# A change to a kernel

A Trainium2 kernel in raw Bass. Each change is traced through the code before it is run; then its result is given, and at the end why.

## The inputs

The reference program's inputs, by name, type and shape:

~~~text
x: float32 [64, 64, 128]
ctx_1024: float32 [64, 64, 128]
mask_Bx1x1xS2_bf1: bool [64, 1, 1, 64]
g_xattn: float32 [2]
g_ffn: float32 [2]
L0_xattn_Wq: float32 [128, 128]
L0_xattn_bq: float32 [128]
L0_xattn_Wqa: float32 [128, 16]
L0_xattn_bqa: float32 [16]
L0_xattn_Wk: float32 [128, 128]
L0_xattn_bk: float32 [128]
L0_xattn_Wka: float32 [128, 16]
L0_xattn_bka: float32 [16]
L0_xattn_Wv: float32 [128, 128]
L0_xattn_bv: float32 [128]
L0_xattn_Wt: float32 [128, 128]
L0_xattn_bt: float32 [128]
L0_xattn_Wp: float32 [128, 128]
L0_xattn_bp: float32 [128]
L0_ffn_W_router: float32 [128, 8]
L0_ffn_b_router: float32 [8]
L0_ffn_W1: float32 [8, 128, 512]
L0_ffn_b1: float32 [8, 512]
L0_ffn_W2: float32 [8, 512, 128]
L0_ffn_b2: float32 [8, 128]
L1_xattn_Wq: float32 [128, 128]
L1_xattn_Wk: float32 [128, 128]
L1_xattn_Wv: float32 [128, 128]
L1_xattn_Wo: float32 [128, 128]
L1_ffn_router_w: float32 [8, 128]
L1_ffn_w1: float32 [8, 128, 512]
L1_ffn_w2: float32 [8, 512, 128]
~~~

## The kernel

This version passes the check below. Parts that the changes do not touch are left out, as marked.

~~~python
from contextlib import ExitStack
import concourse.bass as bass
from concourse import mybir
ALU = mybir.AluOpType
ACT = mybir.ActivationFunctionType
F32 = mybir.dt.float32
F16 = mybir.dt.float16
U32 = mybir.dt.uint32
I32 = mybir.dt.int32
U8 = mybir.dt.uint8
AX = mybir.AxisListType.X
ds = bass.ds
P = 128
D = 128
SEQ = 64
NB = 64
NTOK = NB * SEQ
NT = NTOK // P
CT_TILES = 4
CHUNK = CT_TILES * P
NC = NTOK // CHUNK
NP = NC // 2
CB = CHUNK // SEQ
H, DH = 16, 8
HP = H // 2
HG = 4
E, FF, TOPK = 8, 512, 2
FC = FF // P
SLOTS = NTOK * TOPK
# ... lines 30 to 40 left out
QK_PARTS = ((0, 1, 0), (0, 0, 1))
QK_ROWS = 3 * HG * DH
QK_SCALE = (float(DH) ** -0.5, 1.0)
# ... lines 44 to 50 left out
def build(nc, A, out, until=99):
    ctx = ExitStack()
    with ctx:
# ... lines 54 to 57 left out
        xs = [nc.dram_tensor(f"xs{l}", [XS_ROWS, ROW16], F16).ap() for l in range(2)]
        ys = [nc.dram_tensor(f"ys{l}", [Y_ROWS, D], F32).ap() for l in range(2)]
        qk_dram = [nc.dram_tensor(n, [NC, QK_ROWS, HG, CHUNK], F16).ap() for n in ("q_parts", "k_parts")]
        nmax_dram = nc.dram_tensor("max_rows", [2, HG, HG, HG * CHUNK], F16).ap()
        mask_dram = nc.dram_tensor("mask_row", [NT, P], F16).ap()
        X = sb("X", [P, NT, D])
        XN = sb("XN", [P, NT, D])
        W = sb("W", [P, 11, D])
        wq, wqT, wk, wkT, wv, wtT, wp, wq1T, wk1T, wv1T, wo1T = (W[:, i, :] for i in range(11))
# ... lines 67 to 76 left out
        ident16 = sb("ident16", [P, P], F16)
        tri16 = sb("tri16", [P, P], F16)
        ones16 = sb("ones16", [P, P], F16)
# ... lines 80 to 85 left out
        id_tok = sb("id_tok", [P, NT, TOPK], U32)
# ... lines 87 to 96 left out
        lg = sb("lg", [P, NT, E])
        rtmp = sb("rtmp", [P, 3, 2 * CT_TILES, E])
        rmax = sb("rmax", [P, 4, NT])
        oh = sb("oh", [P, TOPK, NT, E])
        sel16 = sb("sel16", [P, NT, E], F16)
        cum16 = sb("cum16", [P, E], F16)
# ... lines 103 to 106 left out
        wgt = sb("wgt", [P, NT, TOPK])
        adr = sb("adr", [P, TOPK, NT])
        adr_i = sb("adr_i", [P, TOPK, NT], U32)
        pack = sb("pack", [P, 2, CT_TILES, TOPK, ROW16], F16)
        turn = sb("turn", [1, XS_LEAD])
        zrow = sb("zrow", [P, ROW16], F16)
        rxt = sb("rxt", [P, CHUNK])
# ... lines 114 to 131 left out
        mask16 = sb("mask16", [NT, P], F16)
        mask_bias = sb("mask_bias", [P, NT])
        w1h = sb("w1h", [P, E * FF], F16)
        w1l = sb("w1l", [P, E * FF], F16)
# ... lines 136 to 138 left out
        def at(kb, shape, dt=F32):
            size = {F32: 4, U32: 4, F16: 2}[dt]
            n = 1
            for s in shape:
                n *= s
            a = int(kb * 256)
            assert a + n * size // 4 <= WORK // 4, (kb, shape)
            v = work[:, a:a + n * size // 4]
            if dt is not F32:
                v = v.bitcast(dt)
            names = "abcdef"[:len(shape)]
            if len(shape) > 1:
                v = v.rearrange(f"p ({' '.join(names)}) -> p {' '.join(names)}",
                                **{k: s for k, s in zip(names[1:], shape[1:])})
            return v
        ctT = at(52, [NTOK])
        xnT = at(36, [NTOK])
# ... lines 156 to 175 left out
        ssum = at(84.85, [16])
        srec = at(84.95, [16])
        uT = at(85.5, [2, CHUNK])
        w1raw = at(90, [2, FF])
        padt = at(94, [E, 2, ROW16], F16)
        b2b = at(104, [E * D])
        xin = at(0, [XS_LEAD, 2, ROW16], F16)
# ... lines 183 to 189 stand in the diff
        p16 = at(40, [2, 2, 1024], F16)
        q3 = at(32, [2, HG, CHUNK], F16)
        k3 = w2[:, 0:3 * HG * CHUNK // 2].bitcast(F16).rearrange("p (u r n) -> p u r n", u=3, r=HG)
        rmaxq = at(48, [2, CT_TILES, H])
        nmax = at(48.5, [CT_TILES * H])
        nmax16 = at(48.75, [2, CT_TILES * H], F16)
        nmaxT = at(49, [P], F16)
        orec = at(49.25, [32])
        onorm = at(49.5, [2, HP * 2 * DH])
# ... lines 199 to 205 stand in the diff
        PF = PS[:, :, :].rearrange("p b n -> p (b n)")
        def banks(b, n):
            return PF[:, b * 512:b * 512 + n]
        w_in = sem("w_in")
        x_in = [sem(f"x_in{c}") for c in range(NC)]
        pool_step = sem("pool_step")
        consts = sem("consts")
# ... lines 213 to 224 left out
        rt = [{k: sem(f"r{l}_{k}") for k in ("xn", "xT", "xT_sb", "logits", "lg", "mask", "rank",
                                             "rank_read", "ranked", "count", "packed")} for l in range(2)]
# ... lines 227 to 239 left out
        before = [0, rounds[0]]
        y_in = [sem(f"y_in{u}") for u in range(2)]
        x_ff = [sem(f"x_ff{l}") for l in range(2)]
        xn3, x3t_ps, x3t_sb = sem("xn3"), sem("x3t_ps"), sem("x3t_sb")
        qk_ps, qk_hi, qk_lo = sem("qk_ps"), sem("qk_hi"), sem("qk_lo")
        qk_out = [sem(f"qk_out{u}") for u in range(2)]
        mask_rows, mask_T, mask_sb, mask_out = (sem(f"mask_{k}") for k in ("rows", "T", "sb", "out"))
        blank = sem("blank")
# ... lines 248 to 252 left out
        v9_ps, v9_sb, v9_lo = sem("v9_ps"), sem("v9_sb"), sem("v9_lo")
# ... lines 254 to 263 left out
        def expert_tiles(engine, l, step):
            for q in range(XS_LEAD):
                step(0, q)
            with engine.Fori(1, TILES[l] // XS_LEAD) as i:
                for q in range(XS_LEAD):
                    step(i, q)
        def tiles(c):
            return slice(c * CT_TILES, (c + 1) * CT_TILES)
        def cols(c):
            return slice(c * CHUNK, (c + 1) * CHUNK)
        def pair(p):
            return slice(2 * p * CT_TILES, (2 * p + 2) * CT_TILES)
        def slots(l, c):
            return tiles(c if l == 0 else c % 4)
# ... lines 278 to 285 stand in the diff
            return k if rest == 0 and 0 <= k < NC else None
        def pair_at(g, lead):
            k, rest = divmod(g - lead, 2 * CT_TILES)
            return k if rest == 0 and 0 <= k < NP else None
        @block.gpsimd
        def _(pool):
            n = [0]
# ... lines 293 to 322 left out
            g.iota(id_tok[:], [[TOPK * P, NT], [1, TOPK]], base=0, channel_multiplier=TOPK)
# ... lines 324 to 338 left out
            def scatter(l, c, parts=range(CT_TILES)):
                pool.wait_ge(rt[l]["packed"], c + 1)
                pool.wait_ge(rt[l]["ranked"], c // 2 + 1)
                for s in parts:
                    for k in range(TOPK):
# ... lines 344 to 346 left out
            def experts(l):
                def step(i, q):
                    pool.wait_ge(ff["yrow"][q % 2], (i + before[l]) * (XS_LEAD // 2) + q // 2 + 1)
                    g.tensor_tensor(turn[:, q:q + 1], lane[0:1, :], lane[0:1, :], ALU.mult).then_inc(ff["turn"][0], 1)
                    for u in range(2):
                        g.indirect_dma_start(
                            ys[l], bass.IndirectOffsetOnAxis(xin[:, q, u, :].bitcast(U32)[:, D:D + 1], 0),
                            yrow[:, q, u, :], None).then_inc(ff["stored"][q], 16)
                expert_tiles(pool, l, step)
            for c in range(NC):
                scatter(0, c)
            experts(0)
# ... lines 359 to 379 stand in the diff
            for u in range(2):
                pool.wait_ge(scat[1][u], 16 * CT_TILES * TOPK * (NC // 2))
            for q in range(E - 1):
                g.indirect_dma_start(fixs[:, q, :], None, xs[1][0:FIX0, :],
                                     bass.IndirectOffsetOnAxis(fixadr_i[:, q:q + 1], 0)).then_inc(fix_read, 16)
            experts(1)
# ... lines 386 to 389 left out
        def y_rows(l, c):
            return ys[l][c * CHUNK * TOPK:(c + 1) * CHUNK * TOPK, :].rearrange("(s p k) d -> p s (k d)", p=P, k=TOPK)
# ... lines 392 to 395 left out
        def _(sp):
            for c in range(NC):
# ... lines 398 to 433 left out
            for u in range(2):
                sp.wait_ge(scat[0][u], 16 * CT_TILES * TOPK * (NC // 2))
            def experts(l):
                def step(i, q):
                    wait(sp, ff["stored"][q], (i + before[l]) * STORED)
                    load_rows(sp, l, i * XS_LEAD + q, q)
                expert_tiles(sp, l, step)
                for q in range(XS_LEAD):
                    sp.wait_ge(ff["stored"][q], STORED * (before[l] + rounds[l]))
            def y_load(l, c):
                if c >= 2:
                    sp.wait_ge(x_ff[l], c - 1)
                sp.dma_start(yc[:, c % 2, :, :, :].rearrange("p s k d -> p s (k d)"), y_rows(l, c)).then_inc(y_in[c % 2], 16)
            def store(c):
                sp.wait_ge(x_ff[1], c + 1)
                t = slice(c * CT_TILES, (c + 1) * CT_TILES)
                sp.dma_start(out_rows[:, t, :], X[:, t, :]).then_inc(stored, 16)
            experts(0)
            y_load(0, 0)
# ... lines 453 to 476 stand in the diff
                    sp.wait_ge(st_ps, CT_TILES * (c - 2))
                sp.dma_start(k3[0:QK_ROWS, c % 3, :, :], qk_dram[1][c]).then_inc(qk_in[u], 16)
                sp.dma_start(q3[0:QK_ROWS, u, :, :], qk_dram[0][c]).then_inc(qk_in[u], 16)
                blocks(kmask, 1, c, qk_in[u])
                row = mask_dram[tiles(c), :].rearrange("s p -> (s p)").unsqueeze(0).unsqueeze(1)
                sp.dma_start(kmask[96:97, u, :, :, :].rearrange("o j r n -> o (j r) n"),
# ... lines 483 to 488 stand in the diff
            def load_max(c):
                sp.wait_ge(nT_sb, c + 1)
                if c >= 1:
                    sp.wait_ge(n_in, 16 * c)
                for term in range(2):
                    diag = nmax_dram[term].rearrange("j b n -> (j b) n")[0:HG * HG:HG + 1, :]
                    sp.dma_start(diag, nmaxT[64 * term:64 * term + 64, :]).then_inc(n_out, 16)
                if c >= 2:
                    sp.wait_ge(st_ps, CT_TILES * (c - 1))
                sp.wait_ge(n_out, 32 * (c + 1))
                sp.dma_start(qmask[96:104, c % 2, :, :, :].rearrange("p j r n -> p j (r n)"),
                             nmax_dram.rearrange("t j b n -> (t j) b n")).then_inc(n_in, 16)
            def w1_load(e):
# ... lines 502 to 509 stand in the diff
                if c + 2 < NC:
                    load(c + 2)
                w1_load(c)
            sp.wait_ge(st_ps, NT)
            sp.wait_ge(w1_lo[1], E)
            sp.dma_start(w2[:].rearrange("p (e c d) -> p e c d", e=E, c=FC),
# ... lines 516 to 520 left out
            for u in range(2):
                sp.wait_ge(scat[1][u], 16 * CT_TILES * TOPK * (NC // 2))
            experts(1)
            for c in range(NC):
                y_load(1, c)
                if c >= 1:
                    store(c - 1)
            store(NC - 1)
            sp.wait_ge(stored, 16 * NC)
        @block.tensor
        def _(pe):
            t = nc.tensor
            def mm(o, lhsT, rhs, start=True, stop=True):
                return t.matmul(o, lhsT, rhs, start=start, stop=stop, skip_group_check=True)
# ... lines 535 to 537 left out
            mm(PS[:, 4, 0:H], wqT, wa[:, 0, :])
            mm(PS[:, 4, D:2 * D], wtT, wp)
            mm(PS[:, 4, 2 * D:3 * D], wqT, wp)
            mm(PS[0:1, 5, 0:D], btq[:, 0:1], wp)
            mm(PS[:, 5, D:D + 1], wa32[:, 0, :, :].rearrange("p j h -> p (j h)"), bcol[:, 0:1]).then_inc(fold_ps, 1)
            def q_logits(c):
# ... lines 544 to 546 left out
                mm(PS[j:j + 32, 6 + c // 4, :], wqqa, xnT[:, cols(c)]).then_inc(soft["logits"], 1)
            for c in range(NC):
# ... lines 549 to 562 left out
            q_logits(NC - 1)
            def pooled(r, src, w):
# ... lines 565 to 569 left out
                for T in range(NT):
                    ins = mm(PF[:, 1024 + T * 32:1024 + (T + 1) * 32], src[:, T, :],
# ... lines 572 to 574 left out
                for i in range(2):
                    ins = mm(PS[:, 4 + i, :], w, xp[:, i * 512:(i + 1) * 512])
                ins.then_inc(soft["projected"], 1)
            pe.wait_ge(c_done, NC)
            pooled(0, XN, wq)
            pe.wait_ge(gsem["moving"], 1)
            for i in range(2):
                mm(PS[:, 2 + i, :], wkT, gp.rearrange("p b h -> p (b h)")[:, i * 512:(i + 1) * 512])
            pqv = pq.rearrange("p (a j b) -> p a j b", a=2, j=4)
            for j in range(4):
                ins = mm(PS[32 * j:32 * j + 32, 0, 0:16], wka_bk, pqv[:, :, j, :])
            ins.then_inc(gsem["ps"], 1)
            pe.wait_ge(gsem["sb"], 1)
            for b in range(NB):
                c, bb = b // CB, b % CB
                j = 32 * (c % 4)
                ins = mm(PS[j:j + 32, 6 + c // 4, bb * SEQ:(bb + 1) * SEQ], g32[:, b, :], ctT[:, b * SEQ:(b + 1) * SEQ])
            ins.then_inc(soft["logits"], 1)
            pooled(1, ctx_tok, wk)
            def values(c):
                pe.wait_ge(*((u_done, c - 1) if c >= 2 else (soft["head_prod"], 2)))
                mm(PS[:, 4 + c % 2, :], wv, ctT[:, cols(c)]).then_inc(v_ps, 1)
            def attended(c):
# ... lines 598 to 600 left out
                for s in range(CT_TILES):
                    o = PS[:, c % 2, s * D:(s + 1) * D]
                    T = c * CT_TILES + s
                    mm(o, uT[:, c % 2, s * P:(s + 1) * P], wtp, stop=False)
                    mm(o, xnT[:, T * P:(T + 1) * P], wqp, start=False, stop=False)
                    ins = mm(o, onesrow[:], crow[0:1, :], start=False)
                ins.then_inc(att_ps, 1)
            def route_transposed(l, c):
                pe.wait_ge(rt[l]["xn"], c + 1)
                if c >= 1:
                    pe.wait_ge(rt[l]["xT_sb"], c)
                for s in range(CT_TILES):
                    ins = t.transpose(PS[:, BANK_XT[l], s * P:(s + 1) * P], XN[:, slots(l, c).start + s, :], ident[:])
                ins.then_inc(rt[l]["xT"], 1)
            def route_logits(l, c):
                pe.wait_ge(rt[l]["xT_sb"], c + 1)
                if c >= 1:
                    pe.wait_ge(rt[l]["lg"], c)
                for s in range(CT_TILES):
                    ins = mm(PS[:, BANK_LG[l], LG0 + s * E:LG0 + (s + 1) * E], rxt[:, s * P:(s + 1) * P], wr[:, l, :])
                ins.then_inc(rt[l]["logits"], 1)
            def route_rank(l, p):
                pe.wait_ge(rt[l]["mask"], p + 1)
                if p >= 1:
                    pe.wait_ge(rt[l]["rank_read"], p)
                    pe.wait_ge(rt[l]["count"], p)
                t0 = pair(p).start
                for s in range(2 * CT_TILES):
                    o = PS[:, BANK_RANK[l], RANK0 + s * E:RANK0 + (s + 1) * E]
                    mm(o, ones16[:], cum16[:], stop=False)
                    for b in range(s):
                        mm(o, ones16[:], sel16[:, t0 + b, :], start=False, stop=False)
                    ins = mm(o, tri16[:], sel16[:, t0 + s, :], start=False)
                ins.then_inc(rt[l]["rank"], 1)
            def route_total(l):
                pe.wait_ge(rt[l]["count"], NP)
                mm(PS[:, BANK_RANK[l], TOTAL0:TOTAL0 + E], ones16[:], cum16[:]).then_inc(total, 1)
            for p in range(NP + 1):
# ... lines 639 to 644 left out
                if p >= 1:
                    route_rank(0, p - 1)
                for c in (2 * p, 2 * p + 1):
                    if p < NP:
                        route_transposed(0, c)
                        route_logits(0, c)
            route_total(0)
            def experts(l):
# ... lines 653 to 657 left out
                def gather(i, q):
# ... lines 659 to 661 left out
                    o = PS[:, v, 0:TILE].bitcast(F16).rearrange("p (h u n) -> p h u n", h=2, u=2)
# ... lines 663 to 666 left out
                def up(i, q, e):
# ... lines 668 to 670 left out
                    for c in range(FC):
                        o = PF[:, (2 + 2 * v) * 512 + c * TILE:(2 + 2 * v) * 512 + (c + 1) * TILE]
                        for k, (w, h) in enumerate(((w1h, 0), (w1h, 1), (w1l, 0))):
                            ins = mm(o, w[:, ds(e * FF + c * P, P)], xgT[:, v, h, :], start=k == 0, stop=k == 2)
                    ins.then_inc(f["up"][v], 1)
                def down(i, q, e):
# ... lines 677 to 679 left out
                    for u in range(2):
                        for c in range(FC):
                            ins = mm(PS[:, 6 + v, u * D:(u + 1) * D], hid[:, v, c, u * P:(u + 1) * P],
# ... lines 683 to 686 left out
                def round_(i, first, last):
                    for q in range(XS_LEAD):
                        if q < XS_LEAD - 1:
                            gather(i, q + 1)
                        elif not last:
# ... lines 692 to 695 left out
                        elif not first:
# ... lines 697 to 706 left out
                return
            pe.wait_ge(mask_rows, 1)
            t.transpose(PS[:, 4, 0:NT], mask_f[:], ident[0:NT, 0:NT]).then_inc(mask_T, 1)
            for c in range(NC):
                pe.wait_ge(xn3, c + 1)
                if c >= 2:
                    pe.wait_ge(x3t_sb, c - 1)
# ... lines 714 to 724 stand in the diff
                    pe.wait_ge(qk_in[c % 2], 16 * QK_LOADS * (c // 2 + 1))
                if T >= 1:
                    pe.wait_ge(s_max, T)
                for b in range(2):
                    q_ = slice(s * P + b * SEQ, s * P + (b + 1) * SEQ)
                    for r in range(HG):
                        ins = mm(PF[b * SEQ:(b + 1) * SEQ, r * 256:(r + 1) * 256], q3[0:97, c % 2, r, q_],
                                 kmask[0:97, c % 2, :, r, q_])
                ins.then_inc(s_ps, 1)
            def scores_by_key(T):
# ... lines 735 to 740 left out
                for b in range(2):
                    q_ = slice(s * P + b * SEQ, s * P + (b + 1) * SEQ)
                    for r in range(HG):
                        ins = mm(PF[b * SEQ:(b + 1) * SEQ, 1024 + r * 256:1024 + (r + 1) * 256],
                                 k3[0:104, c % 3, r, q_], qmask[0:104, c % 2, :, r, q_])
                ins.then_inc(st_ps, 1)
            def weigh(T):
                c, s = T // CT_TILES, T % CT_TILES
                pe.wait_ge(p_lo, T + 1)
                if s == 0:
                    pe.wait_ge(v9_lo, c + 1)
                if T >= 1:
                    pe.wait_ge(o_norm, T)
                for hp in range(HP):
                    for k, (h, v) in enumerate(((0, v9h), (0, v9l), (1, v9h))):
                        ins = mm(PS[:, 4, hp * 36:(hp + 1) * 36], p16[:, T % 2, h, hp * P:(hp + 1) * P],
# ... lines 757 to 766 left out
            def project_heads(T):
# ... lines 768 to 770 left out
                mm(PS[:, 6, 0:D], oT[:, T % 2, :], wo1T).then_inc(o_ps, 1)
            pe.wait_ge(mask_sb, 1)
            for g in range(G0, G1):
                if 0 <= g < NT:
                    scores_by_key(g)
                if 0 <= g + LEAD < NT:
                    scores(g + LEAD)
                if 0 <= g - 2 < NT:
                    weigh(g - 2)
                if 0 <= g - 3 < NT:
# ... lines 781 to 797 stand in the diff
                if k is not None:
                    pe.wait_ge(nT_sb, k + 1)
                    for s in range(CT_TILES):
# ... lines 801 to 819 stand in the diff
        def _(act):
            a = nc.scalar
            act.wait_ge(w_in, 16 * NW)
            a.activation(gt[:], g4[:], ACT.Tanh).then_inc(gates, 1)
            for c in range(NC):
                act.wait_ge(xt_ps, c + 1)
                a.activation(xnT[:, cols(c)], PS[:, c % 2, :], ACT.Copy).then_inc(xt_done, 1)
                act.wait_ge(c_ps, c + 1)
                a.activation(ctT[:, cols(c)], PS[:, 2 + c % 2, :], ACT.Copy).then_inc(c_done, 1)
            def soft_steps(r):
                act.wait_ge(soft["shifted"], r + 1)
                a.activation(se, sl, ACT.Exp, scale=float(DH) ** -0.5).then_inc(soft["exp"], 1)
                act.wait_ge(soft["pooled"], r + 1)
                a.activation(xp, banks(2, 1024), ACT.Copy).then_inc(soft["pooled_sb"], 1)
# ... lines 834 to 836 left out
            a.activation(g32[:, :, 0:H], banks(2, 1024).rearrange("p (b h) -> p b h", h=H), ACT.Copy).then_inc(gsem["sb"], 1)
            soft_steps(1)
            def route_xT(l, c):
                act.wait_ge(rt[l]["xT"], c + 1)
                if c >= 1:
                    act.wait_ge(rt[l]["logits"], c)
                a.activation(rxt[:], PS[:, BANK_XT[l], :], ACT.Copy).then_inc(rt[l]["xT_sb"], 1)
# ... lines 844 to 850 left out
            def experts(l):
                f, i0 = ff, before[l]
                act.wait_ge(table, l + 1)
                def step(i, q):
# ... lines 855 to 858 left out
                    if l == 0:
                        e = act.value_load(eidx_i[0:1, l, ds(i * XS_LEAD + q, 1)], min_val=0, max_val=E - 1)
                        for c in range(FC):
                            ins = a.activation(hid[:, v, c, :], PF[:, b * 512 + c * TILE:b * 512 + (c + 1) * TILE],
                                               ACT.Relu, bias=b1[:, ds(e * FC + c, 1)], scale=1 / WSCALE)
                    else:
                        ins = a.activation(hid[:, v, :, :].rearrange("p c n -> p (c n)"), banks(b, 1024),
                                           ACT.Gelu, scale=1 / WSCALE)
                    ins.then_inc(f["hid"][v], 1)
                expert_tiles(act, l, step)
            experts(0)
            if until == 2:
                return
            act.wait_ge(mask_T, 1)
# ... lines 873 to 884 stand in the diff
                if 0 <= T < NT:
                    act.wait_ge(st_ps, T + 1)
                    if T >= 2:
                        act.wait_ge(p_lo, T - 1)
                    a.activation(pexp[:, T % 2, :], banks(2, 1024), ACT.Exp, bias=mask_bias[:, T:T + 1]).then_inc(p_done, 1)
                T = g - 3
                if 0 <= T < NT:
# ... lines 892 to 894 left out
                    for h2 in range(2):
                        ph = slice(h2 * 64, h2 * 64 + 64)
                        ins = a.activation(oT[ph, T % 2, :].rearrange("p (b q) -> p b q", b=2),
                                           PS[ph, 5, 0:2 * P].rearrange("p (b h q) -> p b h q", b=2, h=2)[:, :, h2, :],
                                           ACT.Copy)
                    ins.then_inc(oT_sb, 1)
                k = chunk_at(g, 3 - LEAD)
                if k is not None:
# ... lines 903 to 905 left out
                    a.activation(nmaxT, PS[:, 7, 0:P // 2].bitcast(F16), ACT.Copy).then_inc(nT_sb, 1)
                k = chunk_at(g, -2)
                if k is not None:
                    act.wait_ge(v9_ps, k + 1)
                    act.wait_ge(blank, 1)
                    if k >= 2:
                        act.wait_ge(av_ps, CT_TILES * (k - 1))
                    for hb in range(2):
                        ph = slice(hb * 64, hb * 64 + 64)
# ... lines 915 to 925 stand in the diff
        @block.vector
        def _(dve):
            n = [0]
            v_ = nc.vector
            def link(ins):
                n[0] += 1
# ... lines 932 to 935 left out
            def norm(t, slot, done):
# ... lines 937 to 946 left out
                link(v_.tensor_scalar(y.bitcast(I32), z.bitcast(I32), -1.0, float(0x5F3759DF), ALU.mult, ALU.add))
                for _ in range(3):
                    link(v_.scalar_tensor_tensor(out=z, in0=y, scalar=-0.5, in1=y, op0=ALU.mult, op1=ALU.mult))
                    link(tt(z, z, x, ALU.mult))
                    link(v_.scalar_tensor_tensor(out=y, in0=z, scalar=1.5, in1=y, op0=ALU.add, op1=ALU.mult))
                for s in range(w):
                    T = t.start + s
                    ins = v_.tensor_scalar(XN[:, slot + s, :], X[:, T, :], mv[:, T, 0:1], rstd[:, T:T + 1],
                                           ALU.subtract, ALU.mult)
                    if s % CT_TILES == CT_TILES - 1:
                        ins.then_inc(done, 1)
            def split_w1(l, raw, e):
                dve.wait_ge(w1_in[l][e % 2], 16 * (e // 2 + 1))
                o = slice(e * FF, (e + 1) * FF)
                link(v_.tensor_scalar(w1h[:, o], raw[:, e % 2, :], WSCALE, None, ALU.mult))
                v_.scalar_tensor_tensor(out=w1l[:, o], in0=raw[:, e % 2, :], scalar=WSCALE, in1=w1h[:, o],
                                        op0=ALU.mult, op1=ALU.subtract).then_inc(w1_lo[l], 1)
# ... lines 964 to 967 left out
            for c in range(NC):
                dve.wait_ge(x_in[c], 32)
                norm(tiles(c), tiles(c).start, xn_done)
                if c == 0:
# ... lines 972 to 974 left out
                    v_.tensor_scalar(wtp, PS[:, 4, D:2 * D], gt[:, 0:1], None, ALU.mult)
                    v_.tensor_scalar(wqp, PS[:, 4, 2 * D:3 * D], gt[:, 0:1], None, ALU.mult)
                    link(tt(crow[0:1, :], PS[0:1, 5, 0:D], bprow[:], ALU.add))
                    v_.tensor_scalar(crow[0:1, :], crow[0:1, :], gt[0:1, 0:1], None, ALU.mult)
                    tt(qb[:, 0:1], PS[:, 5, D:D + 1], bacol[:, 0:1], ALU.add).then_inc(fold_sb, 1)
            def softmax(r, groups=16):
# ... lines 981 to 983 left out
                dve.wait_ge(soft["logits"], NC + r)
# ... lines 985 to 990 left out
                tt(g3, g3, bc(smx, 2, SEQ), ALU.subtract).then_inc(soft["shifted"], 1)
# ... lines 992 to 994 left out
                tt(e3, e3, bc(srec, 2, SEQ), ALU.mult).then_inc(soft["weights"], 1)
# ... lines 996 to 1003 left out
            def head_sum(r, dst, bias):
                dve.wait_ge(soft["projected"], r + 1)
                p3 = prod.rearrange("p (b h) -> p b h", h=H)
                link(tt(p3, banks(4, 1024).rearrange("p (b h) -> p b h", h=H), bc(hmask[:], 1, NB), ALU.mult))
# ... lines 1008 to 1012 left out
            v_.tensor_scalar(wka_bk, wa32[:, 1, 0, :], bcol[:, 1:2], None, ALU.mult)
            tt(gp, bc(wa[:, 1, :], 1, NB), bc(pq, 2, H), ALU.mult).then_inc(gsem["moving"], 1)
# ... lines 1015 to 1018 left out
            def scaled_values(c):
# ... lines 1020 to 1022 left out
                v_.scalar_tensor_tensor(out=uT[:, c % 2, :].rearrange("p (b l) -> p b l", l=SEQ),
                                        in0=PS[:, 4 + c % 2, :].rearrange("p (b l) -> p b l", l=SEQ),
                                        scalar=bcol[:, 2:3], in1=bc(pkv[:, c * CB:(c + 1) * CB], 2, SEQ),
                                        op0=ALU.add, op1=ALU.mult).then_inc(u_done, 1)
# ... lines 1027 to 1031 left out
            def route_norm(l, p):
                if l == 1 and p >= 2:
                    dve.wait_ge(rt[l]["xT"], 2 * (p - 1))
                norm(pair(p), slots(l, 2 * p).start, rt[l]["xn"])
            def route_lg(l, c):
                t = tiles(c)
                lp = PS[:, BANK_LG[l], LG0:LG0 + CT_TILES * E].rearrange("p (s e) -> p s e", e=E)
                dve.wait_ge(rt[l]["logits"], c + 1)
                if l == 0:
                    tt(lg[:, t, :], lp, bc(brb[:], 1, CT_TILES), ALU.add).then_inc(rt[l]["lg"], 1)
                else:
                    v_.tensor_copy(lg[:, t, :], lp).then_inc(rt[l]["lg"], 1)
            def route_choose(l, p):
                t = pair(p)
                L = lg[:, t, :]
                a_, b_ = rtmp[:, 0, :, :], rtmp[:, 1, :, :]
                rv = bc(rev[:], 1, 2 * CT_TILES)
                dve.wait_ge(rt[l]["lg"], 2 * p + 2)
                link(v_.tensor_reduce(rmax[:, 0, t], L, AX, ALU.max))
                link(tt(a_, L, bc(rmax[:, 0, t], 2, E), ALU.is_equal))
                link(tt(a_, a_, rv, ALU.mult))
                link(v_.tensor_reduce(rmax[:, 1, t], a_, AX, ALU.max))
                link(tt(oh[:, 0, t, :], a_, bc(rmax[:, 1, t], 2, E), ALU.is_equal))
                link(v_.scalar_tensor_tensor(out=b_, in0=oh[:, 0, t, :], scalar=-BIG, in1=L, op0=ALU.mult, op1=ALU.add))
                link(v_.tensor_reduce(rmax[:, 2, t], b_, AX, ALU.max))
                tt(wdif[:, t], rmax[:, 2, t], rmax[:, 0, t], ALU.subtract).then_inc(gap, 1)
                link(tt(a_, b_, bc(rmax[:, 2, t], 2, E), ALU.is_equal))
                link(tt(a_, a_, rv, ALU.mult))
                link(v_.tensor_reduce(rmax[:, 3, t], a_, AX, ALU.max))
                link(tt(oh[:, 1, t, :], a_, bc(rmax[:, 3, t], 2, E), ALU.is_equal))
                tt(sel16[:, t, :], oh[:, 0, t, :], oh[:, 1, t, :], ALU.add).then_inc(rt[l]["mask"], 1)
            def route_rows(l, p):
                t = pair(p)
                a_, b2 = rtmp[:, 0, :, :], rtmp[:, 1:3, :, :]
                dve.wait_ge(rt[l]["rank"], p + 1)
                tt(a_, PS[:, BANK_RANK[l], RANK0:RANK0 + 2 * CT_TILES * E].rearrange("p (s e) -> p s e", e=E),
                   bc(expert_row[:], 1, 2 * CT_TILES), ALU.add).then_inc(rt[l]["rank_read"], 1)
                v_.tensor_reduce(csum[:], sel16[:, t, :].rearrange("p s e -> p e s"), AX, ALU.add)
                dve.wait_ge(rt[l]["rank_read"], p + 1)
                link(tt(b2, oh[:, :, t, :], bc(a_, 1, TOPK), ALU.mult))
                link(v_.tensor_reduce(adr[:, :, t], b2, AX, ALU.add))
                v_.tensor_copy(adr_i[:, :, t], adr[:, :, t]).then_inc(rt[l]["ranked"], 1)
                tt(cum16[:], cum16[:], csum[:], ALU.add).then_inc(rt[l]["count"], 1)
            def route_pack(l, c):
                t, u = tiles(c), c % 2
                if c >= 2:
                    dve.wait_ge(scat[l][u], 16 * CT_TILES * TOPK * (c // 2))
# ... lines 1079 to 1081 left out
                link(tt(pack[:, u, :, 0, D:2 * D], xn, pack[:, u, :, 0, 0:D], ALU.subtract))
                v_.tensor_copy(pack[:, u, :, 1, 0:2 * D], pack[:, u, :, 0, 0:2 * D]).then_inc(rt[l]["packed"], 1)
            def route_weights(l, p):
# ... lines 1085 to 1089 left out
                v_.tensor_scalar(wgt[:, t, 0], wden[:, t], g_, None, ALU.mult)
                v_.scalar_tensor_tensor(out=wgt[:, t, 1], in0=wden[:, t], scalar=g_, in1=wexp[:, t], op0=ALU.mult, op1=ALU.mult)
            def route_table(l):
# ... lines 1093 to 1104 left out
                link(v_.tensor_tensor_scan(incl[:], onesE[:], cnt_s[:], 0.0, ALU.mult, ALU.add))
                link(v_.tensor_scalar(jump[:], cnt_s[:], -1.0, float(CAP), ALU.mult, ALU.add))
                pos, row, er, B = pos128[:, 0:nl], row_f[:, 0:nl], er_f[:, 0:nl], big1[:, 0:nl, :]
                def count(B, at_, o_er, o_row, m):
                    link(tt(B, bc(incl[:], 1, m), bc(at_, 2, E), ALU.is_le))
                    if o_er is not None:
                        link(v_.tensor_reduce(o_er, B, AX, ALU.add))
                    if o_row is not None:
                        link(tt(B, B, bc(jump[:], 1, m), ALU.mult))
# ... lines 1114 to 1119 left out
                else:
# ... lines 1121 to 1124 left out
                    link(v_.tensor_scalar(alt, er, float(P), float(FIX0), ALU.mult, ALU.add))
                    link(tt(alt, alt, row, ALU.subtract))
                    link(tt(alt, alt, er2, ALU.mult))
# ... lines 1128 to 1135 left out
            for p in range(NP + 1):
# ... lines 1137 to 1147 left out
                    route_rows(0, p - 1)
                    for c in (2 * p - 2, 2 * p - 1):
                        route_pack(0, c)
                    route_weights(0, p - 1)
                if p < NP:
                    route_norm(0, p)
                    for c in both:
# ... lines 1155 to 1164 stand in the diff
                    v, m = q % 2, (i + i0) * (XS_LEAD // 2) + q // 2
                    dve.wait_ge(f["xT"][v], m + 1)
                    wait(dve, f["up"][v], m)
                    v_.tensor_copy(xgT[:, v, :, :].rearrange("p h n -> p (h n)"), PS[:, v, 0:TILE].bitcast(F16))\
                        .then_inc(f["xT_sb"][v], 1)
                def result(i, q):
                    v, m = q % 2, (i + i0) * (XS_LEAD // 2) + q // 2
# ... lines 1172 to 1182 left out
                def round_(i, first, last):
                    for q in range(XS_LEAD):
                        if q < XS_LEAD - 1:
                            parts(i, q + 1)
                        elif not last:
# ... lines 1188 to 1190 left out
                        elif not first:
# ... lines 1192 to 1199 left out
            def combine(l, c):
                dve.wait_ge(y_in[c % 2], 16 * (l * NC // 2 + c // 2 + 1))
                for k in range(TOPK):
                    for s in range(CT_TILES):
                        T = c * CT_TILES + s
                        ins = v_.scalar_tensor_tensor(out=X[:, T, :], in0=yc[:, c % 2, s, k, :],
                                                      scalar=wgt[:, T, k:k + 1], in1=X[:, T, :],
                                                      op0=ALU.mult, op1=ALU.add)
                    if k == 0:
                        link(ins)
                ins.then_inc(x_ff[l], 1)
# ... lines 1211 to 1215 left out
            v_.tensor_scalar(mask16[:], mask_f[:], -1.0, -MASKED, ALU.add, ALU.mult)
            link(v_.tensor_scalar(mask_f[:], mask_f[:], -1.0, None, ALU.add))
            v_.tensor_scalar(mask_f[:], mask_f[:], BIG, None, ALU.mult).then_inc(mask_rows, 1)
            v_.tensor_scalar(wo1T, wo1T, gt[:, 1:2], None, ALU.mult)
            link(v_.memset(cum16[:], 0.0))
            v_.memset(v9l, 0.0)
            link(v_.memset(v9h, 0.0))
            for hb in range(2):
                v_.memset(v9h[hb * 64:hb * 64 + 64, :, :, :, hb, DH:DH + 1].rearrange("p u s h n -> p (u s h) n"), 1.0)
# ... lines 1225 to 1238 stand in the diff
                    dve.wait_ge(o_ps, T + 1)
                    tt(X[:, T, :], X[:, T, :], PS[:, 6, 0:D], ALU.add).then_inc(x3_done, 1)
                T = g - 3
                if 0 <= T < NT:
                    o = PS[:, 4, 0:HP * 36].rearrange("p (m h b n) -> p m h b n", m=HP, h=2, b=2)
                    rec = orec.rearrange("p (m h b) -> p b m h", b=2, m=HP)
                    dve.wait_ge(av_ps, T + 1)
# ... lines 1246 to 1248 left out
                    for b in range(2):
                        ins = tt(onorm[:, b, :].rearrange("p (h m d) -> p m h d", h=2, m=HP), o[:, :, :, b, 0:DH],
                                 bc(rec[:, b, :, :], 3, DH), ALU.mult)
                    ins.then_inc(o_norm, 1)
                T = g + LEAD
                if 0 <= T < NT:
# ... lines 1255 to 1258 left out
                    if s == CT_TILES - 1:
# ... lines 1260 to 1262 left out
                        link(v_.tensor_scalar(nmax.rearrange("p (j r s) -> p s r j", j=HG, r=HG),
                                              rmaxq[:, c % 2, :, :].rearrange("p s (r j) -> p s r j", r=HG),
                                              -1.0, None, ALU.mult))
                        link(v_.tensor_copy(nmax16[:, 0, :], nmax))
                        tt(nmax16[:, 1, :], nmax, nmax16[:, 0, :], ALU.subtract).then_inc(n_ready, 1)
# ... lines 1268 to 1274 left out
                if k is not None:
                    dve.wait_ge(v9_sb, k + 1)
                    for hb in range(2):
                        ph = slice(hb * 64, hb * 64 + 64)
                        v9 = [v[ph, k % 2, :, :, hb, 0:DH].rearrange("p s h d -> p (s h) d") for v in (v9h, v9l)]
                        ins = tt(v9[1], PS[ph, 7, :].rearrange("p (n d) -> p n d", d=DH), v9[0], ALU.subtract)
                    ins.then_inc(v9_lo, 1)
                k = pair_at(g, 12)
# ... lines 1283 to 1304 stand in the diff
            experts(1)
            for c in range(NC):
                combine(1, c)
_OUT = ((NB, SEQ, D), "float32")
def kernel(**inputs):
    import numpy as np
# ... lines 1311 to 1347 left out
~~~

## The check

Each version is built for the chip and then run in the instruction-level simulator with its race detector on. The run must end, and the outputs must be finite and agree with the reference within bounds. A version can fail by a data race, a semaphore race, a deadlock, NaN or inf, wrong values, a read of memory that it has not written, or a refusal by the build. The simulator fills memory that was never written with NaN and refuses most reads of bytes that still belong to an earlier tile.

## Change 1, to the kernel above

~~~diff
--- before.py
+++ after.py
@@ -183,7 +183,7 @@
         xgT = at(8.25, [2, 2, TILE], F16)
         hid = at(10.25, [2, FC, TILE])
         yrow = at(18.5, [XS_LEAD, 2, D])
-        yc = at(26.5, [2, CT_TILES, TOPK, D])
+        yc = at(44, [2, CT_TILES, TOPK, D])
         fixs = at(104, [7, ROW16], F16)
         qmask = at(0, [2, HG, HG, CHUNK], F16)
         kmask = at(77.5, [2, HG, HG, CHUNK], F16)
@@ -199,7 +199,8 @@
         oT = at(50.5, [2, P])
         v9h = at(68, [2, CT_TILES, H, 2, DH + 1], F16)
         v9l = at(72.5, [2, CT_TILES, H, 2, DH + 1], F16)
-        qk16 = at(105.5, [2, 2, CHUNK], F16)
+        xnT1 = at(40, [2, CHUNK])
+        qk16 = w1l[:, 0:8 * CHUNK].rearrange("p (u w h n) -> p u w h n", u=2, w=2, h=2)
         w1raw1 = w2[:, 3 * HG * CHUNK // 2:3 * HG * CHUNK // 2 + 2 * FF].rearrange("p (u n) -> p u n", u=2)
         pexp = XN[:, NT // 2:NT, :].rearrange("p (u t) d -> p u (t d)", u=2)
         PS = ctx.enter_context(nc.psum_tensor("PS", [P, 8, 512], F32))
@@ -278,8 +279,9 @@
         NW = 12
         QK_LOADS = 3 + HG
         LEAD = 6
-        G0, G1 = -LEAD - 2, NT + 15
+        G0, G1 = -LEAD - 2, NT + 12
         BANK_XT, BANK_LG, BANK_RANK = (2, 7), (3, 7), (6, 7)
+        BANK_Q, BANK_K = (2, 5), (3, 6)
         LG0, RANK0, TOTAL0 = 256, 320, 384
         def chunk_at(g, lead):
             k, rest = divmod(g - lead, CT_TILES)
@@ -359,21 +361,19 @@
             if until == 2:
                 return
             g.memset(kmask[:, 0, :, :, :], 0.0).then_inc(k_blank, 1)
-            pool.wait_ge(x_ff[0], NC)
+            pool.wait_ge(x_ff[0], 1)
             g.memset(qmask[:, 0, :, :, :], 0.0).then_inc(q_blank, 1)
-            for which in range(2):
-                pool.wait_ge(qk_out[which], 48 * NC)
             g.memset(kmask[:, 1, :, :, :], 0.0).then_inc(k_blank, 1)
             g.memset(qmask[:, 1, :, :, :], 0.0).then_inc(q_blank, 1)
             pool.wait_ge(filled, 16 * (E + 1))
-            for step in range(NT + 22):
+            for step in range(NT + 19):
                 if step < NT:
                     pool.wait_ge(p_hi, step + 1)
                     if step >= 2:
                         pool.wait_ge(av_ps, step - 1)
                     g.tensor_tensor(p16[:, step % 2, 1, :], pexp[:, step % 2, :], p16[:, step % 2, 0, :],
                                     ALU.subtract).then_inc(p_lo, 1)
-                p_, rest = divmod(step - 22, 2 * CT_TILES)
+                p_, rest = divmod(step - 19, 2 * CT_TILES)
                 if 0 <= p_ < NP:
                     scatter(1, 2 * p_ + rest // CT_TILES, (rest % CT_TILES,))
             pool.wait_ge(table, 2)
@@ -453,24 +453,14 @@
             y_load(0, 1)
             sp.wait_ge(mask_rows, 1)
             sp.dma_start(mask_dram, mask16[:]).then_inc(mask_out, 16)
-            for c in range(NC):
-                if c + 2 < NC:
-                    y_load(0, c + 2)
-                for which in range(2):
-                    sp.wait_ge(qk_lo, 2 * c + which + 1)
-                    for third, part in enumerate(QK_PARTS[which]):
-                        rows = qk_dram[which][c, third * 32:(third + 1) * 32]
-                        sp.dma_start(rows.rearrange("i r n -> r i n"), qk16[:, which, part, :]).then_inc(qk_out[which], 16)
-            sp.wait_ge(blank, 1)
-            sp.wait_ge(mask_out, 16)
-            for which in range(2):
-                sp.wait_ge(qk_out[which], 48 * NC)
             def blocks(dst, which, c, s_):
                 for j in range(HG):
                     sp.dma_start(dst[j:QK_ROWS:HG, c % 2, j, :, :], qk_dram[which][c, j:QK_ROWS:HG]).then_inc(s_, 16)
             def load(c):
                 u = c % 2
                 sp.wait_ge(k_blank, u + 1)
+                for which in range(2):
+                    sp.wait_ge(qk_out[which], 48 * (c + 1))
                 if c >= 2:
                     sp.wait_ge(s_ps, CT_TILES * (c - 1))
                 if c >= 3:
@@ -483,6 +473,8 @@
                              row.broadcast_to([1, H, CHUNK])).then_inc(qk_in[u], 16)
             def load_blocks(c):
                 sp.wait_ge(q_blank, c % 2 + 1)
+                for which in range(2):
+                    sp.wait_ge(qk_out[which], 48 * (c + 1))
                 if c >= 2:
                     sp.wait_ge(st_ps, CT_TILES * (c - 1))
                 blocks(qmask, 0, c, qm_in[c % 2])
@@ -502,8 +494,24 @@
                 if e >= 2:
                     sp.wait_ge(w1_lo[1], e - 1)
                 sp.dma_start(w1raw1[:, e % 2, :], A["w1_1"][e]).then_inc(w1_in[1][e % 2], 16)
-            load(0)
-            load(1)
+            for c in range(NC):
+                if c == 0:
+                    for ahead in (2, 3, 4, 5):
+                        y_load(0, ahead)
+                elif c % 2 == 0 and c + 5 < NC:
+                    y_load(0, c + 4)
+                    y_load(0, c + 5)
+                for n, which in enumerate((1, 0)):
+                    sp.wait_ge(qk_lo, 2 * c + n + 1)
+                    for third, part in enumerate(QK_PARTS[which]):
+                        rows = qk_dram[which][c, third * 32:(third + 1) * 32]
+                        sp.dma_start(rows.rearrange("i r n -> r i n"), qk16[:, c % 2, which, part, :])\
+                            .then_inc(qk_out[which], 16)
+                if c in (4, 5):
+                    if c == 4:
+                        sp.wait_ge(blank, 1)
+                        sp.wait_ge(mask_out, 16)
+                    load(c - 4)
             for c in range(NC):
                 load_blocks(c)
                 load_max(c)
@@ -714,11 +722,11 @@
                 for s in range(CT_TILES):
                     ins = t.transpose(PS[:, c % 2, s * P:(s + 1) * P], XN[:, c * CT_TILES + s, :], ident[:])
                 ins.then_inc(x3t_ps, 1)
-                if c >= 1:
-                    pe.wait_ge(qk_lo, 2 * c)
+                if c >= 2:
+                    pe.wait_ge(qk_lo, 2 * (c - 1))
+                mm(PS[:, BANK_K[c % 2], :], wk1T, ctT[:, cols(c)]).then_inc(qk_ps, 1)
                 pe.wait_ge(x3t_sb, c + 1)
-                mm(PS[:, 2, :], wq1T, xnT[:, cols(c)]).then_inc(qk_ps, 1)
-                mm(PS[:, 3, :], wk1T, ctT[:, cols(c)]).then_inc(qk_ps, 1)
+                mm(PS[:, BANK_Q[c % 2], :], wq1T, xnT1[:, c % 2, :]).then_inc(qk_ps, 1)
             def scores(T):
                 c, s = T // CT_TILES, T % CT_TILES
                 if s == 0:
@@ -781,17 +789,17 @@
                     heads_transposed(g - 3)
                 if 0 <= g - 4 < NT:
                     project_heads(g - 4)
-                k = pair_at(g, 21)
-                if k is not None:
-                    route_rank(1, k)
+                k = pair_at(g, 17)
+                if k is not None:
+                    route_logits(1, 2 * k + 1)
                 k = chunk_at(g, 3 - LEAD)
                 if k is not None:
                     pe.wait_ge(n_ready, k + 1)
-                    m = (g - 16) // 8 + 1
-                    if k % 2 == 1 and m >= 1:
-                        pe.wait_ge(rt[1]["lg"], 2 * m - 1)
-                    if k % 2 == 0 and m >= 1:
-                        pe.wait_ge(rt[1]["rank_read"], m)
+                    before_lg, before_rank = (g - 17) // 8 + 1, (g - 18) // 8 + 1
+                    if before_lg >= 1:
+                        pe.wait_ge(rt[1]["lg"], 2 * before_lg)
+                    if before_rank >= 1:
+                        pe.wait_ge(rt[1]["rank_read"], before_rank)
                     t.transpose(PS[:, 7, 0:P // 2].bitcast(F16), nmax16.rearrange("p k n -> p (k n)"), ident16[:])\
                         .then_inc(nT_ps, 1)
                 k = chunk_at(g, -2)
@@ -801,19 +809,21 @@
                         T = k * CT_TILES + s
                         ins = mm(PS[:, 7, s * D:(s + 1) * D], ctT[:, T * P:(T + 1) * P], wv1T)
                     ins.then_inc(v9_ps, 1)
-                for half, lead in ((0, 15), (1, 19)):
-                    k = pair_at(g, lead)
-                    if k is not None:
-                        c = 2 * k + half
-                        pe.wait_ge(v9_lo, min(c + 5, NC))
-                        if c >= 1:
-                            pe.wait_ge(rt[1]["lg"], c)
-                        if half == 0 and k >= 1:
-                            pe.wait_ge(rt[1]["rank_read"], k)
-                        route_transposed(1, c)
-                    k = pair_at(g, lead + 1)
-                    if k is not None:
-                        route_logits(1, 2 * k + half)
+                k = pair_at(g, 18)
+                if k is not None:
+                    pe.wait_ge(v9_lo, min(2 * k + 6, NC))
+                    route_rank(1, k)
+                k = pair_at(g, 15)
+                if k is not None:
+                    pe.wait_ge(v9_lo, min(2 * k + 5, NC))
+                    if k >= 1:
+                        pe.wait_ge(rt[1]["rank_read"], k)
+                    route_transposed(1, 2 * k)
+                k = pair_at(g, 16)
+                if k is not None:
+                    route_logits(1, 2 * k)
+                    pe.wait_ge(rt[1]["lg"], 2 * k + 1)
+                    route_transposed(1, 2 * k + 1)
             route_total(1)
             experts(1)
         @block.scalar
@@ -873,12 +883,13 @@
             a.activation(mask_bias[:], PS[:, 4, 0:NT], ACT.Copy).then_inc(mask_sb, 1)
             for c in range(NC):
                 act.wait_ge(x3t_ps, c + 1)
-                a.activation(xnT[:, cols(c)], PS[:, c % 2, :], ACT.Copy).then_inc(x3t_sb, 1)
-                for which in range(2):
-                    act.wait_ge(qk_ps, 2 * c + which + 1)
-                    if c >= 1:
-                        act.wait_ge(qk_out[which], 48 * c)
-                    a.activation(qk16[:, which, 0, :], PS[:, 2 + which, :], ACT.Copy, scale=QK_SCALE[which]).then_inc(qk_hi, 1)
+                a.activation(xnT1[:, c % 2, :], PS[:, c % 2, :], ACT.Copy).then_inc(x3t_sb, 1)
+                for n, (which, bank) in enumerate(((1, BANK_K), (0, BANK_Q))):
+                    act.wait_ge(qk_ps, 2 * c + n + 1)
+                    if c >= 2:
+                        act.wait_ge(qk_out[which], 48 * (c - 1))
+                    a.activation(qk16[:, c % 2, which, 0, :], PS[:, bank[c % 2], :], ACT.Copy, scale=QK_SCALE[which])\
+                        .then_inc(qk_hi, 1)
             act.wait_ge(mask_sb, 1)
             for g in range(G0, G1):
                 T = g
@@ -915,11 +926,11 @@
                         ins = a.activation(v9h[ph, k % 2, :, :, hb, 0:DH].rearrange("p s h d -> p (s h) d"),
                                            PS[ph, 7, :].rearrange("p (n d) -> p n d", d=DH), ACT.Copy)
                     ins.then_inc(v9_sb, 1)
-                for half, lead in ((0, 15), (1, 19)):
-                    k = pair_at(g, lead)
+                for half in range(2):
+                    k = pair_at(g, 15 + half)
                     if k is not None:
                         route_xT(1, 2 * k + half)
-                k = pair_at(g, 20)
+                k = pair_at(g, 17)
                 if k is not None:
                     route_exp(1, k)
             experts(1)
@@ -1155,10 +1166,11 @@
                         route_lg(0, c)
             route_table(0)
             def parts_of_projection(c):
-                for which in range(2):
-                    dve.wait_ge(qk_hi, 2 * c + which + 1)
-                    v_.scalar_tensor_tensor(out=qk16[:, which, 1, :], in0=PS[:, 2 + which, :], scalar=QK_SCALE[which],
-                                            in1=qk16[:, which, 0, :], op0=ALU.mult, op1=ALU.subtract).then_inc(qk_lo, 1)
+                for n, (which, bank) in enumerate(((1, BANK_K), (0, BANK_Q))):
+                    dve.wait_ge(qk_hi, 2 * c + n + 1)
+                    v_.scalar_tensor_tensor(out=qk16[:, c % 2, which, 1, :], in0=PS[:, bank[c % 2], :],
+                                            scalar=QK_SCALE[which], in1=qk16[:, c % 2, which, 0, :],
+                                            op0=ALU.mult, op1=ALU.subtract).then_inc(qk_lo, 1)
             def experts(l):
                 f, i0 = ff, before[l]
                 def parts(i, q):
@@ -1225,14 +1237,16 @@
             for p in range(NP):
                 for c in (2 * p, 2 * p + 1):
                     combine(0, c)
-                    if p >= 1:
-                        parts_of_projection(c - 2)
                 dve.wait_ge(x_ff[0], 2 * p + 2)
                 norm(pair(p), pair(p).start, xn3)
+                if p == 0:
+                    v_.memset(q3[96:97, :, :, :], 1.0)
+                    v_.memset(k3[96:104, :, :, :], 1.0).then_inc(blank, 1)
+                else:
+                    parts_of_projection(2 * p - 2)
+                    parts_of_projection(2 * p - 1)
             parts_of_projection(NC - 2)
             parts_of_projection(NC - 1)
-            v_.memset(q3[96:97, :, :, :], 1.0)
-            v_.memset(k3[96:104, :, :, :], 1.0).then_inc(blank, 1)
             for g in range(G0, G1):
                 T = g - 5
                 if 0 <= T < NT:
@@ -1283,22 +1297,25 @@
                 if k is not None:
                     dve.wait_ge(x3_done, 2 * CT_TILES * (k + 1))
                     route_norm(1, k)
-                for half, lead in ((0, 16), (1, 20)):
-                    k = pair_at(g, lead)
+                for half in range(2):
+                    k = pair_at(g, 16 + half)
                     if k is not None:
                         route_lg(1, 2 * k + half)
-                k = pair_at(g, 20)
+                k = pair_at(g, 17)
                 if k is not None:
                     route_choose(1, k)
-                k = pair_at(g, 21)
+                k = pair_at(g, 18)
                 if k is not None:
                     route_rows(1, k)
                     route_pack(1, 2 * k)
-                k = pair_at(g, 22)
+                k = pair_at(g, 19)
                 if k is not None:
                     route_pack(1, 2 * k + 1)
                     route_weights(1, k)
                 k = chunk_at(g, 3)
+                if k == 0:
+                    for which in range(2):
+                        dve.wait_ge(qk_out[which], 48 * NC)
                 if k is not None:
                     split_w1(1, w1raw1, k)
             route_table(1)
~~~

### Trace

1. Hunks in order.
 - `yc` moves to 44 KB. `xnT1` is new at 40 KB. `qk16` moves into `w1l` and gains a chunk-parity index.
 - `G1` shrinks to NT + 12. `BANK_Q` is (2, 5) and `BANK_K` is (3, 6).
 - Pool: `x_ff[0]` wait drops from NC to 1, the `qk_out` waits go, step lead 22 becomes 19.
 - SP: the projection-store loop is rewritten with K before Q, `load(0)` and `load(1)` move inside it, and `load`/`load_blocks` gain `qk_out` waits.
 - PE: `qk_lo` wait relaxed to two chunks back; K is projected first.
 - PE, ACT, DVE: routing leads shift in bank 7.
 - ACT: `qk_out` wait relaxed to `48 * (c - 1)` from c = 2.
 - DVE: projection parts follow the pair's norm, memsets move to p = 0, and a `qk_out` wait is added before `split_w1`.

2. Space and overlaps. `yc` is 2·4·2·128·4 = 8192 bytes, 44 to 52 KB, ending where `ctT` starts. `xnT1` is 2·512·4 = 4 KB, 40 to 44 KB. Both lie in the old `xnT` (36 to 52 KB), used in the first attention phase, before the layer-0 experts. `p16` takes 40 to 48 KB and `rmaxq` to `oT` take 48 to 51.5 KB, all in the main loop. DVE finishes every `combine(0, c)` before its main loop, and the first `n_ready`, hence the first `load_max` and `st_ps`, comes from there. Layer-1 `y_load` follows `experts(1)`. No printed overlap stays open.

3. `qk16` in `w1l`: 8·512 = 4096 fp16 columns, exactly E·FF. ACT's first write follows `qk_ps`, which PE raises after its layer-0 expert matmuls in program order. Does `split_w1(1, ...)` overwrite it early? At g = 3, `dve.wait_ge(qk_out[which], 48 * NC)` waits for every store, so the reuse is covered.

4. Pool's earlier memsets. `qmask` fills 0 to 32 KB and `kmask` 77.5 to 109.5 KB. With `yc` and `qk16` gone from those ranges, the remaining tenants are expert buffers. `x_ff[0] >= 1` needs `y_load(0, 0)`, issued after SP has waited for every `ff["stored"]`. `padt` at 94 KB is filled and drained in omitted lines; the removed waits were on projection stores.

5. Could the prologue deadlock? SP at c = 0 issues `y_load(0, 2..5)`, needing `x_ff[0]` up to 4, which is `combine(0, 3)`. DVE runs combines 0, 1, norm, memsets, combines 2, 3, norm, then parts 0 and 1, so this proceeds. SP c = 2 loads 6 and 7, needing `x_ff[0]` 5 and 6; DVE reaches combines 4 and 5 with loads 4 and 5 already issued. ACT c = 2 needs `qk_out` 48 from stores SP issues at c = 0. SP at c = 4 waits `blank`, raised at p = 0. `load(1)` needs `k_blank` 2, which Pool gives after `x_ff[0]` 1. Progress is possible throughout.

6. Is `qk_out` still a sound completion count? Each chunk and `which` has three DMAs, 48 in all: `.then_inc(qk_out[which], 16)`. Before the change ACT waited `48 * c` before refilling the sole buffer, so SP could not issue chunk c until all earlier stores had landed.
 Now ACT has `if c >= 2: act.wait_ge(qk_out[which], 48 * (c - 1))`. First trips: c = 0 and c = 1 have no such wait, so DVE produces `qk_lo` 1 to 4 back to back. SP issues chunk 0 after `qk_lo` 1 and 2, then chunk 1 after 3 and 4. Nothing on SP between them waits for `qk_out`, so six DMAs may be in flight on `qk_out[1]`, and six on `qk_out[0]`.
 At c = 2 ACT waits for 48, intended as all of chunk 0, then overwrites `qk16[:, 0, which, 0, :]`.

7. Does the shared SP queue rescue it? The Trainium skill's DMA page says completion is not FIFO per issuing engine, and that two DMAs in flight sharing one semaphore let a threshold pass before the earlier one has landed; it asks for one semaphore per in-flight slot. With chunk 0 at 40 and chunk 1 at 8, the wait at 48 passes while a chunk-0 DMA still reads the buffer ACT is about to overwrite. Different increments can meet this wait, and no printed line prevents it. By contrast `qk_in`, `y_in` and `w1_in` are split by parity; `qk_out` is indexed only by `which`.

8. Middle trip, c = 3: ACT waits 96 for chunks 0 and 1 while chunk 2 may already be issued, since SP needs only `qk_lo` 5 and 6. The same mixing applies. In `load(0)` the wait for 48 follows SP's issue of chunk 4. `load(1)` at 96 and later ones likewise count a stream with several chunks outstanding. The final waits at `48 * NC` are full counts and safe.

9. PSUM in the prologue. Banks 2/5 hold Q and 3/6 hold K. PE waits `qk_lo >= 2 * (c - 1)`, so at c = 2 both chunk-0 parts have been read before banks 3 and 2 are reused. Bank 4's mask transpose is disjoint. `xnT1` slot 0 is rewritten by ACT at c = 2 after `x3t_ps` 3; in-order PE puts that transpose after both chunk-0 projections.

10. Bank 7 in the main loop. At g = 17 PE runs `route_logits(1, 1)`, then waits `lg` 2 before the nmax transpose: (17 − 17)//8 + 1 = 1, doubled. DVE raises `lg` at g = 17 after its `n_ready`, with no printed dependency back on that transpose. At g = 18 `route_rank` waits `v9_lo` 6, raised by DVE earlier in the same trip. The last pair ends at 24 + 19 = 43 < 44, and Pool's last scatter is step 50 < 51. The routing shift closes.

11. Weighing. The certain structural fault is `qk_out[which]`, one counter for two chunks in flight with partial-count waits. It is met first at ACT's c = 2 wait, ahead of `load(0)`. The underlying overwrite is also a possible data race, but the ambiguous wait precedes the write it guards. The forecast is that the run will be rejected for a semaphore race on `qk_out`.

Verdict before the run: it fails with a semaphore race (chance of passing: 7 in 100).

### Result

The version failed with a semaphore race.

~~~text
SemaphoreRace: Activation (I-11422) waits for semaphore $222 qk_out1 >= 48, which can be met by SP (I-1744) (incremented it to 16), SP (I-1745) (incremented it to 32), SP (I-1746) (incremented it to 48) and also by SP (I-1745) (incremented it to 32), SP (I-1746) (incremented it to 48), SP (I-1752) (incremented it to 64): on hardware the wait may pass after either.
~~~

## Trying a fix

Steps 6 and 7 found it: at `c = 2` Activation's wait for `qk_out1` >= 48 means I-1744 to I-1746, but I-1752, likely chunk 1's first K store, can replace I-1744. Adjacent chunks need separate counters; `load` and `load_blocks` need the same cure.

~~~diff
--- before.py
+++ after.py
@@ -460,6 +460,5 @@
                 u = c % 2
                 sp.wait_ge(k_blank, u + 1)
-                for which in range(2):
-                    sp.wait_ge(qk_out[which], 48 * (c + 1))
+                sp.wait_ge(qk_out[u], 96 * (c // 2 + 1))
                 if c >= 2:
                     sp.wait_ge(s_ps, CT_TILES * (c - 1))
@@ -474,6 +473,5 @@
             def load_blocks(c):
                 sp.wait_ge(q_blank, c % 2 + 1)
-                for which in range(2):
-                    sp.wait_ge(qk_out[which], 48 * (c + 1))
+                sp.wait_ge(qk_out[c % 2], 96 * (c // 2 + 1))
                 if c >= 2:
                     sp.wait_ge(st_ps, CT_TILES * (c - 1))
@@ -507,5 +505,5 @@
                         rows = qk_dram[which][c, third * 32:(third + 1) * 32]
                         sp.dma_start(rows.rearrange("i r n -> r i n"), qk16[:, c % 2, which, part, :])\
-                            .then_inc(qk_out[which], 16)
+                            .then_inc(qk_out[c % 2], 16)
                 if c in (4, 5):
                     if c == 4:
@@ -887,6 +885,6 @@
                 for n, (which, bank) in enumerate(((1, BANK_K), (0, BANK_Q))):
                     act.wait_ge(qk_ps, 2 * c + n + 1)
-                    if c >= 2:
-                        act.wait_ge(qk_out[which], 48 * (c - 1))
+                    if c >= 2 and n == 0:
+                        act.wait_ge(qk_out[c % 2], 96 * (c // 2))
                     a.activation(qk16[:, c % 2, which, 0, :], PS[:, bank[c % 2], :], ACT.Copy, scale=QK_SCALE[which])\
                         .then_inc(qk_hi, 1)
~~~

Six stores give 96 per chunk on its parity's counter. Activation waits for chunk c - 2 before chunk c can be stored, so later increments follow the counted ones, also for the waits in `load` and `load_blocks`. DVE's final 48 * NC per counter equals four chunks of 96. No semaphore is added. The main risk is a hidden fault in Pool's earlier memsets or in the left-out lines; a pass is likelier than not. Chance of passing: 77 in 100.

The patched version passed the check.

The run confirms the patch for the simulator; the patched version was not run on a chip. It cures the fault: each half of `qk16` has its own counter, and every wait asks for whole chunks of 96. It adds a little order: Activation's K copy of a chunk now waits for the Q stores two chunks back too. Both halves of the buffer stay, and no printed line needs further mending. No run tested the changes in `load` and `load_blocks` alone.

## Why change 1 failed

The deciding rule is in the Trainium skill's DMA page: completion is not FIFO, and DMAs in flight that share a semaphore can fill each other's count. Before the change, ACT's wait for `48 * c` asked for every store issued so far on that counter before the sole buffer was refilled, so no later store could fill the count. By that page the failing wait could pass too early on a chip as well; that was not run.

The trace in hindsight. The forecast was right, by the right cause. Steps 6 and 7 decided it. Step 4 is false at "the remaining tenants are expert buffers": the `kmask` range, 77.5 to 109.5 KB, also holds `ssum`, `srec` and `uT` of the first attention. Step 6 is false at "until all earlier stores had landed": the old wait covered only earlier stores of the same `which`. Step 10's "raised by DVE earlier in the same trip" rests on a left-out lead line. Step 8's waits in `load(0)` and `load(1)` are ambiguous by the same rule, though the message names only ACT's wait; the patched version makes them count whole chunks of one half. Step 8 goes too far at "later ones likewise": from `load(4)` on they follow, through `nT_sb` 3 and `n_ready` 3, DVE's full wait at g = 3. The pass of the patched version leaves the overlap, deadlock and bank 7 checks uncontradicted in the simulator.

To carry over. When one buffer becomes two and stores of both halves may be in flight on one semaphore, check each wait on it for less than everything issued. Every increment that the wait does not count must be ordered after the wait or after the increments that it counts. A semaphore for each half, with its refill waiting for that half's earlier stores, is one way to get this.
